# A change to a kernel

A Trainium2 kernel in Tile for eight cores. Each change is traced through the code before it is run; then its result is given, and at the end why.

## The inputs

From the reference program:

~~~python
kernel_name = 'mk_prb_d2_jaxref_r8_26be14'
~~~

The reference program's inputs, by name, type and shape, before any split over the cores:

~~~text
L0_attn_x: bfloat16 [32, 256, 128]
L0_attn_Wq: bfloat16 [128, 128]
L0_attn_bq: bfloat16 [128]
L0_attn_Wk: bfloat16 [128, 128]
L0_attn_bk: bfloat16 [128]
L0_attn_Wv: bfloat16 [128, 128]
L0_attn_bv: bfloat16 [128]
L0_attn_Wo: bfloat16 [128, 128]
L0_attn_bo: bfloat16 [128]
L0_ffn_gate_w: bfloat16 [8, 128]
L0_ffn_wg: bfloat16 [8, 128, 176]
L0_ffn_wu: bfloat16 [8, 128, 176]
L0_ffn_wd: bfloat16 [8, 176, 128]
L0_ffn_swg: bfloat16 [128, 352]
L0_ffn_swu: bfloat16 [128, 352]
L0_ffn_swd: bfloat16 [352, 128]
L1_attn_Wq: bfloat16 [128, 128]
L1_attn_bq: bfloat16 [128]
L1_attn_Wk: bfloat16 [128, 128]
L1_attn_bk: bfloat16 [128]
L1_attn_Wv: bfloat16 [128, 128]
L1_attn_bv: bfloat16 [128]
L1_attn_Wu: bfloat16 [128, 128]
L1_attn_bu: bfloat16 [128]
L1_attn_Wo: bfloat16 [128, 128]
L1_attn_bo: bfloat16 [128]
L1_attn_scale: bfloat16 [128]
L1_ffn_w_router: bfloat16 [8, 128]
L1_ffn_w1: bfloat16 [8, 128, 512]
L1_ffn_b1: bfloat16 [8, 512]
L1_ffn_w2: bfloat16 [8, 512, 128]
L1_ffn_b2: bfloat16 [8, 128]
~~~

## The kernel

This version passes the check below.

~~~python
import numpy as np
import concourse.tile as tile
import concourse.bass as bass
from concourse import mybir
AF = mybir.ActivationFunctionType
ALU = mybir.AluOpType
BF = mybir.dt.bfloat16
F32 = mybir.dt.float32
U32 = mybir.dt.uint32
PSUM = bass.MemoryType.PSUM
ENG = mybir.EngineType
def input_shard_spec():
    return {"L0_attn_x": (("core_a", "core_b", "hbm"), None, None)}
def kernel(tc, ins, outs):
    nc = tc.nc
    NI0 = 11
    H = 512
    const = tc.alloc_tile_pool(name="const", bufs=1)
    work = tc.alloc_tile_pool(name="work", bufs=1)
    wk2 = tc.alloc_tile_pool(name="wk2", bufs=2)
    hp = tc.alloc_tile_pool(name="hp", bufs=12)
    psy = tc.alloc_tile_pool(name="psy", bufs=1, space=PSUM)
    psf = tc.alloc_tile_pool(name="psf", bufs=4, space=PSUM)
    psa = tc.alloc_tile_pool(name="psa", bufs=2, space=PSUM)
    def ff(name):
        return psf.tile([128, H], F32, name=name, tag="ff")
    def ff4(name):
        return psf.tile([128, H], BF, name=name, tag="ff")
    def at(name, shape=(128, H), dt=F32):
        return psa.tile(list(shape), dt, name=name, tag="at")
    order = tc.manual_schedule(engines={ENG.Activation, ENG.PE, ENG.DVE, ENG.Pool})
    order.__enter__()
    nc.scalar.preload_act_table_set("natural_log_exp_and_others")
    ii = np.arange(128)
    tab = np.concatenate([np.eye(128), ii[:, None] // 8 == ii[None, :] // 8, 0.5 * (ii[:, None] // 16 == ii[None, :] // 16),
                          0.5 * (ii[:, None] <= ii[None, :]), np.tile(np.arange(8), (128, 1))], axis=1).astype(np.float32)
    tb = const.tile([128, 520], BF, name="tb")
    tab_d = nc.inline_tensor(tab, name="tab_d")
    nc.gpsimd.dma_start(out=tb[:, 0:128], in_=tab_d[:, 0:128])
    ident, bd8, bd16, tri, iota8 = tb[:, 0:128], tb[:, 128:256], tb[:, 256:384], tb[:, 384:512], tb[:, 512:520]
    xrows = ins["L0_attn_x"].rearrange("b s c -> (b s) c")
    x_sb = [const.tile([128, 4, 128], BF, name="x_sb%d" % h) for h in range(2)]
    for h in range(2):
        nc.sync.dma_start(out=x_sb[h][:].rearrange("p (b u) c -> p b (u c)", b=2), in_=xrows[h * H:(h + 1) * H, :].rearrange("(b p u) c -> p b (u c)", b=2, u=2))
    w0n = const.tile([128, 4, 128], BF, name="w0n")
    for j, n in enumerate(("Wk", "Wv", "Wq", "Wo")):
        nc.sync.dma_start(out=w0n[:, j, :], in_=ins["L0_attn_" + n][:, :])
    grw = const.tile([16, 128], BF, name="grw")
    nc.sync.dma_start(out=grw[0:8, :], in_=ins["L0_ffn_gate_w"][:, :])
    nc.sync.dma_start(out=grw[8:16, :], in_=ins["L1_ffn_w_router"][:, :])
    cb = const.tile([128, 5], F32, name="cb")
    kvb = const.tile([128, 2, 256], BF, name="kvb")
    nc.vector.memset(kvb[:, :, 0:128], 1.0)
    nc.vector.memset(kvb[:, :, 128:256], 0.0)
    ones = const.tile([128, H], BF, name="ones")
    nc.vector.memset(ones[:], 1.0)
    sel = const.tile([128, 128], BF, name="sel")
    nc.vector.memset(sel[:], 0.0)
    nc.vector.memset(sel[0:2, :], 1.0)
    def col(j, n):
        nc.gpsimd.dma_start(out=cb[:, j:j + 1], in_=ins[n][:].unsqueeze(1))
    def rowbc(name):
        t = const.tile([1, 4, 128], BF, name=name + "_r")
        nc.gpsimd.dma_start(out=t[:], in_=ins[name][:].unsqueeze(0).unsqueeze(0).broadcast_to([1, 4, 128]))
        return t
    col(0, "L0_attn_bq")
    nc.gpsimd.dma_start(out=kvb[0:1, :, 0:128], in_=ins["L0_attn_bk"][:].unsqueeze(0).unsqueeze(0).broadcast_to([1, 2, 128]))
    nc.gpsimd.dma_start(out=kvb[0:1, :, 128:256], in_=ins["L0_attn_bv"][:].unsqueeze(0).unsqueeze(0).broadcast_to([1, 2, 128]))
    bo0 = rowbc("L0_attn_bo")
    nc.gpsimd.dma_start(out=tb[:, 128:520], in_=tab_d[:, 128:520])
    col(1, "L1_attn_bq")
    col(2, "L1_attn_bk")
    col(3, "L1_attn_scale")
    swg = const.tile([128, 352], BF, name="swg")
    swu = const.tile([128, 352], BF, name="swu")
    swd = const.tile([128, 3, 128], BF, name="swd")
    wg = const.tile([128, 8 * 176], BF, name="wg")
    wu = const.tile([128, 8 * 176], BF, name="wu")
    wd = const.tile([128, NI0, 128], BF, name="wd")
    nc.sync.dma_start(out=swg[:], in_=ins["L0_ffn_swg"][:, :])
    nc.sync.dma_start(out=swu[:], in_=ins["L0_ffn_swu"][:, :])
    nc.sync.dma_start(out=swd[:, 0:2, :], in_=ins["L0_ffn_swd"][0:256, :].rearrange("(k p) h -> p k h", p=128))
    nc.sync.dma_start(out=swd[0:96, 2, :], in_=ins["L0_ffn_swd"][256:352, :])
    nc.sync.dma_start(out=wg[:].rearrange("c (e i) -> c e i", e=8), in_=ins["L0_ffn_wg"].rearrange("e c i -> c e i"))
    nc.sync.dma_start(out=wu[:].rearrange("c (e i) -> c e i", e=8), in_=ins["L0_ffn_wu"].rearrange("e c i -> c e i"))
    nc.sync.dma_start(out=wd[:], in_=ins["L0_ffn_wd"].rearrange("e (j i) h -> (e j) i h", i=NI0))
    w1n = const.tile([128, 5, 128], BF, name="w1n")
    for j, n in enumerate(("Wq", "Wk", "Wv", "Wu", "Wo")):
        nc.sync.dma_start(out=w1n[:, j, :], in_=ins["L1_attn_" + n][:, :])
    w1 = const.tile([128, 8 * 512], BF, name="w1")
    nc.sync.dma_start(out=w1[:].rearrange("c (e d) -> c e d", e=8), in_=ins["L1_ffn_w1"].rearrange("e c d -> c e d"))
    w2 = const.tile([128, 8, 4, 128], BF, name="w2")
    nc.sync.dma_start(out=w2[:], in_=ins["L1_ffn_w2"].rearrange("e (p k) c -> p e k c", k=4))
    bv1 = rowbc("L1_attn_bv")
    bo1 = rowbc("L1_attn_bo")
    bu1 = const.tile([1, 128], BF, name="bu1")
    nc.gpsimd.dma_start(out=bu1[:], in_=ins["L1_attn_bu"][:].unsqueeze(0))
    b1 = const.tile([128, 8, 4], BF, name="b1")
    nc.sync.dma_start(out=b1[:], in_=ins["L1_ffn_b1"].rearrange("e (p k) -> p e k", k=4))
    b2 = const.tile([8, 128], BF, name="b2")
    nc.gpsimd.dma_start(out=b2[:], in_=ins["L1_ffn_b2"][:, :])
    eps_ln = const.tile([128, 1], F32, name="eps_ln")
    nc.vector.memset(eps_ln[:], 1e-5)
    expo = const.tile([128, 8], F32, name="expo")
    nc.vector.memset(expo[:, 0:4], -0.5)
    nc.vector.memset(expo[:, 4:8], 0.5)
    neg1 = const.tile([128, 1], F32, name="neg1")
    nc.vector.memset(neg1[:], -1.0)
    y0, x1, ws1, wsT, xnT, xmT, q0 = ([None] * 2 for _ in range(7))
    last_act, last_pool = [None], [None]
    def mm(out, lhsT, rhs, start, stop):
        nc.tensor.matmul(out, lhsT, rhs, start=start, stop=stop)
    def st2(t):
        o = (t // 2) * 256 + t % 2
        return slice(o, o + 255, 2)
    def tl(t):
        return slice(t * 128, (t + 1) * 128)
    def stats(src, mv):
        st = wk2.tile([128, 4, 6], F32, name="st")
        for t in range(4):
            nc.vector.bn_stats(out=st[:, t, :], in_=src[:, t, :])
        for t in range(4):
            nc.vector.bn_aggr(out=mv[:, t, :], in_=st[:, t, :])
    def normalise(src, xn, mv, rs):
        for t in range(4):
            nc.vector.tensor_scalar(out=xn[:, t, :], in0=src[:, t, :], scalar1=mv[:, t, 0:1], scalar2=rs[:, t:t + 1], op0=ALU.subtract, op1=ALU.mult)
    def transpose4(src, p):
        for t in range(4):
            nc.tensor.transpose(p[:, tl(t)], src[:, t, :], ident)
        return p
    def route1(lg, pre, n):
        mx = wk2.tile([128, n, 8], F32, name=pre + "mx")
        ix = wk2.tile([128, n, 8], U32, name=pre + "ix")
        for t in range(n):
            nc.vector.max(out=mx[:, t, :], in_=lg[:, t, :])
        for t in range(n):
            nc.vector.max_index(out=ix[:, t, :], in_max=mx[:, t, :], in_values=lg[:, t, :])
        d = wk2.tile([128, n], F32, name=pre + "d")
        nc.vector.tensor_tensor(out=d[:], in0=mx[:, :, 1], in1=mx[:, :, 0], op=ALU.subtract)
        th = wk2.tile([128, n], F32, name=pre + "th")
        nc.scalar.activation(th[:], d[:], AF.Tanh, scale=0.5)
        fx = wk2.tile([128, n, 2], F32, name=pre + "fx")
        nc.vector.tensor_copy(fx[:], ix[:, :, 0:2])
        oh = wk2.tile([128, 2, n, 8], F32, name=pre + "oh")
        for k in range(2):
            nc.vector.tensor_tensor(out=oh[:, k], in0=iota8.unsqueeze(1).broadcast_to([128, n, 8]), in1=fx[:, :, k:k + 1].broadcast_to([128, n, 8]), op=ALU.is_equal)
        return th, oh
    def route2(th, oh, pre, n):
        w = wk2.tile([128, 2, n], F32, name=pre + "w")
        nc.vector.tensor_scalar(out=w[:, 0, :], in0=th[:], scalar1=-0.5, scalar2=0.5, op0=ALU.mult, op1=ALU.add)
        nc.vector.tensor_scalar(out=w[:, 1, :], in0=th[:], scalar1=0.5, scalar2=0.5, op0=ALU.mult, op1=ALU.add)
        den = wk2.tile([128, n], F32, name=pre + "den")
        nc.vector.scalar_tensor_tensor(out=den[:], in0=w[:, 0, :], scalar=1e-20, in1=w[:, 1, :], op0=ALU.add, op1=ALU.add)
        nc.vector.reciprocal(den[:], den[:])
        nc.vector.tensor_tensor(out=w[:], in0=w[:], in1=den[:].unsqueeze(1).broadcast_to([128, 2, n]), op=ALU.mult)
        for k in range(2):
            nc.vector.tensor_tensor(out=oh[:, k], in0=oh[:, k], in1=w[:, k, :].unsqueeze(2).broadcast_to([128, n, 8]), op=ALU.mult)
        ws = wk2.tile([128, n, 8], F32, name=pre + "ws")
        nc.vector.tensor_tensor(out=ws[:], in0=oh[:, 0], in1=oh[:, 1], op=ALU.add)
        return ws
    def spread(ws, pre, n):
        wr = wk2.tile([128, n, 8, 16], BF, name=pre + "wr")
        nc.vector.tensor_copy(wr[:].rearrange("p t e j -> p (t e) j"), ws[:].rearrange("p t e -> p (t e)").unsqueeze(2).broadcast_to([128, n * 8, 16]))
        return wr
    def route3(wr, pre, h=0):
        p = at(pre + "wbp")
        for t in range(4):
            mm(p[:, tl(t)], wr[:, 4 * h + t, :, :].rearrange("p e j -> p (e j)"), ident, True, True)
        wb = work.tile([128, H], BF, name=pre + "wb", bufs=2)
        nc.scalar.activation(wb[:], p[:], AF.Copy)
        return wb
    mv0 = [work.tile([128, 4, 2], F32, name="mv0_%d" % h) for h in range(2)]
    rs0 = [work.tile([128, 4], F32, name="rs0_%d" % h) for h in range(2)]
    xn = [work.tile([128, 4, 128], BF, name="xn%d" % h) for h in range(2)]
    lg0 = work.tile([128, 8, 8], F32, name="lg0")
    xT = work.tile([128, 2, H], BF, name="xT")
    gT = const.tile([128, 48], BF, name="gT")
    wt = psy.tile([128, H], F32, name="wt", tag="y1")
    def warm(n, cols=H):
        for _ in range(n):
            mm(wt[:, 0:cols], ones[:, 0:128], ones[:, 0:cols], True, True)
    warm(6)
    w0 = const.tile([128, 512], BF, name="w0")
    wkv0, wq0, wo0 = w0[:, 0:256], w0[:, 256:384], w0[:, 384:512]
    p = at("w0T", (128, H), BF)
    for j in range(3):
        nc.tensor.transpose(p[:, tl(j)], w0n[:, j, :], ident)
    warm(2)
    for h in range(2):
        stats(x_sb[h], mv0[h])
    for h in range(2):
        nc.scalar.activation(rs0[h][:], mv0[h][:, :, 1], AF.Ln, bias=eps_ln[:])
        nc.scalar.activation(rs0[h][:], rs0[h][:], AF.Exp, scale=-0.5)
        if h == 0:
            nc.scalar.activation(w0[:, 0:384], p[:, 0:384], AF.Copy)
    for h in range(2):
        normalise(x_sb[h], xn[h], mv0[h], rs0[h])
        xnT[h] = work.tile([128, H], BF, name="xnT%d" % h)
        px, pt = at("xnTp", (128, H), BF), at("xTp", (128, H), BF)
        for t in range(4):
            nc.tensor.transpose(px[:, tl(t)], xn[h][:, t, :], ident)
            if h == 1:
                nc.tensor.transpose(pt[:, tl(t)], x_sb[h][:, t, :], ident)
        nc.vector.tensor_copy(xnT[h][:], px[:])
        if h == 0:
            transpose4(x_sb[h], pt)
            warm(2, 384)
        nc.scalar.activation(xT[:, h, :], pt[:], AF.Copy)
    gst = work.tile([16, 6], F32, name="gst")
    gmv = work.tile([16, 2], F32, name="gmv")
    nc.vector.bn_stats(out=gst[:], in_=grw[:])
    nc.vector.bn_aggr(out=gmv[:], in_=gst[:])
    gc = work.tile([16, 128], F32, name="gc")
    nc.vector.tensor_scalar(out=gc[:], in0=grw[:], scalar1=gmv[:, 0:1], scalar2=None, op0=ALU.subtract)
    ghl = work.tile([16, 2, 128], BF, name="ghl")
    nc.vector.tensor_copy(ghl[:, 0, :], gc[:])
    nc.vector.tensor_tensor(out=ghl[:, 1, :], in0=gc[:], in1=ghl[:, 0, :], op=ALU.subtract)
    qe, ke, kt, vt, qp, kvp = ([None] * 2 for _ in range(6))
    nc.vector.tensor_scalar(out=cb[:, 4:5], in0=cb[:, 0:1], scalar1=1.0, scalar2=None, op0=ALU.add)
    for h in range(2):
        qe[h] = work.tile([128, H], BF, name="qe%d" % h)
        ke[h] = work.tile([128, 4, 128], BF, name="ke%d" % h)
        kt[h] = work.tile([128, 4, 128], BF, name="kt%d" % h)
        vt[h] = work.tile([128, 4, 128], BF, name="vt%d" % h)
        q0[h] = work.tile([128, H], BF, name="q0_%d" % h)
        if h == 1:
            gps = at("gps", (128, 48), BF)
            nc.tensor.transpose(gps[:, 0:16], ghl[:, 0, :], tb[0:16, 0:16])
            nc.tensor.transpose(gps[:, 16:32], ghl[:, 1, :], tb[0:16, 0:16])
            nc.tensor.transpose(gps[:, 32:48], grw[:], tb[0:16, 0:16])
            nc.vector.tensor_copy(gT[:], gps[:])
        qp[h] = ff("qp")
        mm(qp[h][:], wq0, xnT[h][:], True, True)
        nc.scalar.activation(qe[h][:], qp[h][:], AF.Exp, bias=cb[:, 0:1])
        nc.vector.tensor_scalar(out=qe[h][:], in0=qe[h][:], scalar1=1.0, scalar2=None, op0=ALU.min)
        nc.vector.scalar_tensor_tensor(out=q0[h][:], in0=qp[h][:], scalar=cb[:, 4:5], in1=qe[h][:], op0=ALU.add, op1=ALU.max)
        for u in range(2):
            kvp = ff("kvp") if h == 0 else psy.tile([128, H], F32, name="kvp", tag="y%d" % u)
            us = slice(2 * u, 2 * u + 2)
            mm(kvp[:], sel[:], kvb[:], True, False)
            for k in range(2):
                mm(kvp[:, 256 * k:256 * k + 256], xnT[h][:, tl(2 * u + k)], wkv0, False, k == 1)
            v3 = kvp[:].rearrange("p (t f) -> p t f", t=2)
            nc.scalar.activation(ke[h][:, us, :], v3[:, :, 0:128], AF.Exp, bias=neg1[:])
            nc.scalar.activation(vt[h][:, us, :], v3[:, :, 128:256], AF.Copy)
            nc.vector.scalar_tensor_tensor(out=kt[h][:, us, :], in0=ke[h][:, us, :], scalar=1.0, in1=v3[:, :, 0:128], op0=ALU.min, op1=ALU.max)
    qx = [const.tile([128, 8, H], BF, name="qx%d" % h) for h in range(2)]
    nc.gpsimd.memset(qx[0][:], 0.0)
    silu = nc.scalar.preload_act_table_set("silu_and_others")
    order.__exit__(None, None, None)
    w1T = const.tile([128, 512], BF, name="w1T")
    wq1, wk1, wv1, wu1 = (w1T[:, tl(j)] for j in range(4))
    wo1 = const.tile([128, 128], BF, name="wo1")
    wb0 = [None] * 2
    def gate():
        lp = at("lp", (128, 8, 8))
        for t in range(8):
            c = xT[:, t // 4, tl(t % 4)]
            mm(lp[:, t, :], c, gT[:, 0:8], True, False)
            mm(lp[:, t, :], c, gT[:, 16:24], False, True)
        for h in range(2):
            nc.vector.tensor_tensor(out=lg0[:, 4 * h:4 * h + 4, :], in0=lp[:, 4 * h:4 * h + 4, :], in1=rs0[h][:].unsqueeze(2).broadcast_to([128, 4, 8]), op=ALU.mult)
        th, oh = route1(lg0, "r0", 8)
        wr = spread(route2(th, oh, "r0", 8), "r0", 8)
        yield
        for h in range(2):
            wb0[h] = route3(wr, "r0", h)
        yield
    def open0(h):
        y0[h] = psy.tile([128, 4, 128], F32, name="y0_%d" % h, tag="y%d" % h)
        mm(y0[h][:], ident, x_sb[h][:], True, False)
        mm(y0[h][:], ones[0:1, 0:128], bo0[:], False, False)
    def attn0(h):
        p = at("kvT", (128, 2, 128))
        for b in range(2):
            for u in range(2):
                mm(p[:, b, :], vt[h][:, 2 * b + u, :], kt[h][:, 2 * b + u, :], u == 0, u == 1)
        kvm = wk2.tile([128, 2, 128], BF, name="kvm")
        nc.vector.tensor_tensor(out=kvm[:], in0=p[:], in1=bd8.unsqueeze(1).broadcast_to([128, 2, 128]), op=ALU.mult)
        yield
        p = at("mp", (128, 2, 128))
        for b in range(2):
            mm(p[:, b, :], kvm[:, b, :], wo0, True, True)
        mo = wk2.tile([128, 2, 128], BF, name="mo")
        nc.scalar.activation(mo[:], p[:], AF.Copy)
        yield
        for t in range(4):
            mm(y0[h][:, t, :], q0[h][:, tl(t)], mo[:, t // 2, :], False, False)
        yield
    def weights0():
        p = at("woT0", (128, 128), BF)
        nc.tensor.transpose(p[:], w0n[:, 3, :], ident)
        nc.scalar.activation(wo0, p[:], AF.Copy)
        yield
    def weights1():
        p = at("w1T", (128, H), BF)
        transpose4(w1n, p)
        nc.scalar.activation(w1T[:], p[:], AF.Copy)
        yield
        p = at("woT", (128, 128), BF)
        nc.tensor.transpose(p[:], w1n[:, 4, :], ident)
        nc.vector.tensor_scalar(out=wo1[:], in0=p[:], scalar1=cb[:, 3:4], scalar2=0.5, op0=ALU.mult, op1=ALU.mult)
        yield
    def norm1(h):
        x1[h] = work.tile([128, 4, 128], F32, name="x1_%d" % h)
        nc.scalar.activation(x1[h][:], y0[h][:], AF.Copy)
        mv = work.tile([128, 4, 2], F32, name="mv1_%d" % h)
        rs = work.tile([128, 4], F32, name="rs1_%d" % h)
        stats(x1[h], mv)
        nc.vector.tensor_scalar(out=rs[:], in0=mv[:, :, 1], scalar1=1e-5, scalar2=None, op0=ALU.add)
        nc.gpsimd.tensor_tensor(out=rs[:], in0=rs[:], in1=expo[:, 0:4], op=ALU.pow)
        yield
        xm = work.tile([128, 4, 128], BF, name="xm%d" % h)
        normalise(x1[h], xm, mv, rs)
        yield
        p = transpose4(xm, at("xmTp", (128, H), BF))
        xmT[h] = work.tile([128, H], BF, name="xmT%d" % h)
        xo, xi = xmT[h][:].rearrange("c (b p u) -> c b u p", b=2, u=2), p[:].rearrange("c (b u p) -> c b u p", b=2, u=2)
        nc.scalar.activation(xo, xi, AF.Copy)
        yield
    qk1, vu1 = [None] * 2, [None] * 2
    def qk(h):
        pq = [ff("qk%d" % j) for j in range(2)]
        for j, w in enumerate((wq1, wk1)):
            mm(pq[j][:], w, xmT[h][:], True, True)
        fill = at("fill")
        for _ in range(4 + 4 * h):
            mm(fill[:], ident, xmT[h][:], True, True)
        ee = [wk2.tile([128, H], BF, name="ee%d" % j) for j in range(2)]
        for j in range(2):
            last_act[0] = nc.scalar.activation(ee[j][:], pq[j][:], AF.Exp, bias=cb[:, 1 + j:2 + j]).ins
        qk1[h] = [work.tile([128, H], BF, name="qk%d_%d" % (j, h)) for j in range(2)]
        for j in range(2):
            nc.vector.tensor_scalar(out=ee[j][:], in0=ee[j][:], scalar1=1.0, scalar2=-1.0, op0=ALU.min, op1=ALU.add)
            nc.vector.scalar_tensor_tensor(out=qk1[h][j][:], in0=pq[j][:], scalar=cb[:, 1 + j:2 + j], in1=ee[j][:], op0=ALU.add, op1=ALU.max)
            if j == 0:
                for e in range(8):
                    nc.sync.dma_start(out=qx[h][16 * e:16 * e + 16, e, :], in_=qk1[h][0][16 * e:16 * e + 16, :])
    def router1(h):
        lp = at("lp1", (128, 4, 8))
        for t in range(4):
            mm(lp[:, t, :], xmT[h][:, st2(t)], gT[:, 40:48], True, True)
        lg = wk2.tile([128, 4, 8], F32, name="lg1")
        nc.vector.tensor_copy(lg[:], lp[:])
        th, oh = route1(lg, "r1", 4)
        yield
        ws1[h] = route2(th, oh, "r1", 4)
        wsb = wk2.tile([128, 4, 8], BF, name="wsb")
        nc.vector.tensor_copy(wsb[:], ws1[h][:])
        yield
        p = at("wsTp")
        for t in range(4):
            mm(p[0:8, tl(t)], wsb[:, t, :], ident, True, True)
        wsT[h] = work.tile([8, H], BF, name="wsT%d" % h)
        nc.scalar.activation(wsT[h][:], p[0:8, :], AF.Copy)
        yield
    def vu(h):
        p = at("vp", (128, 4, 128))
        mm(p[:], ones[0:1, 0:128], bv1[:], True, False)
        for t in range(4):
            mm(p[:, t, :], xmT[h][:, tl(t)], wv1, False, t == 3)
        tv = wk2.tile([128, 4, 128], BF, name="tv")
        nc.scalar.activation(tv[:], p[:], AF.Tanh, scale=0.5)
        v1 = work.tile([128, 4, 128], BF, name="v1_%d" % h)
        nc.vector.scalar_tensor_tensor(out=v1[:], in0=tv[:], scalar=1.0, in1=p[:], op0=ALU.add, op1=ALU.mult)
        yield
        p = at("up1")
        mm(p[:], bu1[:], ones[0:1, :], True, False)
        mm(p[:], wu1, xmT[h][:], False, True)
        tu = wk2.tile([128, H], BF, name="tu")
        nc.scalar.activation(tu[:], p[:], AF.Tanh, scale=0.5)
        u1 = work.tile([128, H], BF, name="u1_%d" % h)
        nc.vector.scalar_tensor_tensor(out=u1[:], in0=tu[:], scalar=1.0, in1=p[:], op0=ALU.add, op1=ALU.mult)
        vu1[h] = (v1, u1)
        yield
    def attn1(h):
        (q1, k1), (v1, u1) = qk1[h], vu1[h]
        p = at("kTp", (128, 2, 128), BF)
        for b in range(2):
            nc.tensor.transpose(p[:, b, :], k1[:, tl(2 * b)], ident)
        kk = wk2.tile([128, 2, 128], BF, name="kk")
        nc.vector.tensor_copy(kk[:], p[:])
        yield
        p = at("sp", (128, 2, 128))
        for b in range(2):
            mm(p[:, b, :], kk[:, b, :], v1[:, 2 * b, :], True, True)
        s1 = wk2.tile([128, 2, 128], BF, name="s1")
        nc.vector.tensor_tensor(out=s1[:], in0=p[:], in1=bd16.unsqueeze(1).broadcast_to([128, 2, 128]), op=ALU.mult)
        yield
        en = [None] * 4
        def energy(t, g):
            p = at("ep", (128, 4, 128))
            mm(p[:], k1[:, tl(t)], qx[h][:, 4 * g:4 * g + 4, tl(t)], True, True)
            if g == 0:
                en[t] = wk2.tile([128, 8, 128], BF, name="en")
            o, mask = en[t][:, 4 * g:4 * g + 4, :], tri.unsqueeze(1).broadcast_to([128, 4, 128])
            if h == 0 and g == 0 and t % 2 == 0:
                er = wk2.tile([128, 4, 128], BF, name="er")
                nc.scalar.activation(er[:], p[:], AF.Copy)
                nc.gpsimd.tensor_tensor(out=o, in0=er[:], in1=mask, op=ALU.mult)
            else:
                nc.vector.tensor_tensor(out=o, in0=p[:], in1=mask, op=ALU.mult)
        osb = work.tile([128, 4, 128], F32, name="osb%d" % h)
        ss = work.tile([128, 4], F32, name="ss%d" % h)
        def values(t):
            op = at("op", (128, 128))
            odd = t % 2 == 1
            if odd:
                mm(op[:], q1[:, tl(t)], s1[:, t // 2, :], True, False)
            for e in range(8):
                es = slice(16 * e, 16 * e + 16)
                mm(op[:, es], en[t][:, e, :], v1[:, t, es], not odd, (not odd) or e == 7)
            nc.vector.tensor_copy(osb[:, t, :], op[:])
            sq = hp.tile([128, 128], BF, name="sq")
            nc.scalar.activation(sq[:], op[:], AF.Square, accum_out=ss[:, t:t + 1])
        for t in range(4):
            energy(t, 0)
            yield
            energy(t, 1)
            yield
            if t > 0:
                values(t - 1)
                yield
        values(3)
        ri = work.tile([128, 4], F32, name="ri%d" % h)
        nc.vector.tensor_scalar(out=ri[:], in0=ss[:], scalar1=1.0 / 128.0, scalar2=None, op0=ALU.mult)
        nc.gpsimd.tensor_tensor(out=ri[:], in0=ri[:], in1=expo[:, 4:8], op=ALU.pow)
        yield
        nc.vector.tensor_scalar(out=ri[:], in0=ri[:], scalar1=1e-8, scalar2=None, op0=ALU.add)
        nc.vector.reciprocal(ri[:], ri[:])
        on = wk2.tile([128, 4, 128], BF, name="on")
        for t in range(4):
            nc.vector.tensor_scalar(out=on[:, t, :], in0=osb[:, t, :], scalar1=ri[:, t:t + 1], scalar2=None, op0=ALU.mult)
        yield
        p = transpose4(on, at("otp", (128, H), BF))
        g1 = wk2.tile([128, H], BF, name="g1")
        nc.vector.tensor_tensor(out=g1[:], in0=p[:], in1=u1[:], op=ALU.mult)
        yield
        p = at("pj", (128, 4, 128))
        mm(p[:], ones[0:1, 0:128], bo1[:], True, False)
        for t in range(4):
            mm(p[:, t, :], wsT[h][:, tl(t)], b2[:], False, False)
            mm(p[:, t, :], g1[:, st2(t)], wo1[:], False, t == 3)
        nc.vector.tensor_tensor(out=x1[h][:], in0=p[:], in1=x1[h][:], op=ALU.add)
        yield
    def chunk0(h, n):
        i = n - 3
        if i >= 0:
            m = 128
            lw, uw, dw = wg[:, i::NI0], wu[:, i::NI0], wd[:, i, :]
        else:
            m = 128 if n < 2 else 96
            lw, uw, dw = swg[:, n * 128:n * 128 + m], swu[:, n * 128:n * 128 + m], swd[0:m, n, :]
        gp, up = ff("gp"), ff("up")
        mm(gp[0:m, :], lw, xnT[h][:], True, True)
        mm(up[0:m, :], uw, xnT[h][:], True, True)
        sg = hp.tile([128, H], BF, name="sg")
        last_act[0] = nc.scalar.activation(sg[0:m, :], gp[0:m, :], AF.Silu).ins
        hu = hp.tile([128, H], BF, name="hu")
        if i >= 0:
            uv = up
            if h == 1 and i in (4, 6, 8):
                uv = hp.tile([128, H], BF, name="us")
                nc.scalar.activation(uv[:], up[:], AF.Copy)
            nc.vector.tensor_tensor(out=hu[:], in0=uv[:], in1=sg[:], op=ALU.mult)
            hh = hp.tile([128, H], BF, name="hh")
        else:
            us = hp.tile([128, H], BF, name="us")
            nc.scalar.activation(us[0:m, :], up[0:m, :], AF.Copy)
            nc.gpsimd.tensor_tensor(out=hu[0:m, :], in0=us[0:m, :], in1=sg[0:m, :], op=ALU.mult)
            hh = hu
        def weigh():
            if i >= 0:
                eng = nc.vector if i >= NI0 - 2 or i % 3 == 1 else nc.gpsimd
                w = eng.tensor_tensor(out=hh[:], in0=hu[:], in1=wb0[h][:], op=ALU.mult).ins
                if eng is nc.gpsimd:
                    last_pool[0] = w
        def down():
            for t in range(4):
                mm(y0[h][:, t, :], hh[0:m, tl(t)], dw, False, n == 13 and t == 3)
        return weigh, down
    hs, eo = {}, [None]
    obs = [[work.tile([128, 4, 128], BF, name="ob0")], [work.tile([128, 2, 128], BF, name="ob1_%d" % j) for j in range(2)]]
    def chunk1(h, i):
        e, k = i // 4, i % 4
        up = ff("up2")
        o = e * 512 + k
        mm(up[:], w1[:, o:o + 509:4], xmT[h][:], True, True)
        sg = hp.tile([128, H], BF, name="sg")
        last_act[0] = nc.scalar.activation(sg[:], up[:], AF.Gelu, bias=b1[:, e, k:k + 1]).ins
        hs[h, i] = sg
    def down1(h, e, t):
        if t == 0:
            eo[0] = psy.tile([128, 4, 128], F32, name="eo", tag="y%d" % (e % 2))
        p = eo[0]
        for k in range(4):
            mm(p[:, t, :], hs[h, 4 * e + k][:, st2(t)], w2[:, e, k, :], k == 0, k == 3)
        if t == 3:
            for t in range(4):
                nc.vector.scalar_tensor_tensor(out=(obs[h][0] if e == 7 else x1[h])[:, t, :], in0=p[:, t, :], scalar=ws1[h][:, t, e:e + 1], in1=x1[h][:, t, :], op0=ALU.mult, op1=ALU.add)
    def open_last():
        for j in range(2):
            eo.append(at("el", (128, 2, 128)))
            mm(eo[1 + j][:], sel[32:33, :], ones[32:33, 0:256], True, False)
    def last1(k):
        for t in range(4):
            mm(eo[1 + t // 2][:, t % 2, :], hs[1, 28 + k][:, st2(t)], w2[:, 7, k, :], False, k == 3 and t % 2 == 1)
        if k == 3:
            for t in range(4):
                nc.vector.scalar_tensor_tensor(out=obs[1][t // 2][:, t % 2, :], in0=eo[1 + t // 2][:, t % 2, :], scalar=ws1[1][:, t, 7:8], in1=x1[1][:, t, :], op0=ALU.mult, op1=ALU.add)
    def finish(h, n=1):
        F = H // n
        orows = outs[0].rearrange("b s c -> (b s) c").rearrange("(r h b p u) c -> h b p r (u c)", r=8, h=2, b=2, u=2)
        for j in range(n):
            every = work.tile([128, 8, F], BF, name="every%d_%d" % (h, j))
            with tc.collective(replica_groups=[list(range(8))], shared_outs=[every[:]], sems=1) as cc:
                (recv,) = cc.sems
                cc.remote_dma_broadcast_einops(every[:], obs[h][j][:].rearrange("p t c -> p (t c)"), remote_sem=recv, repeat="R p f -> S p R f")
                cc.wait_inc(recv, 16, acquire=[every[:]])
            for b in range(2 // n):
                nc.sync.dma_start(out=orows[h, j + b], in_=every[:, :, 256 * b:256 * b + 256])
    LAG0, LAG1 = 5, 7
    steps = {}
    def put(f, *slots):
        g = f() if callable(f) else f
        for n in slots:
            steps.setdefault(n, []).append(g)
    n0, n1 = norm1(0), norm1(1)
    r0, r1 = router1(0), router1(1)
    v0, v1 = vu(0), vu(1)
    gt = gate()
    put(gt, 0, 5)
    put(weights0(), 0)
    put(attn0(0), 1, 3, 5)
    put(attn0(1), 6, 8, 10)
    put(weights1(), 7, 9)
    put(n0, 19, 23, 26)
    put(r0, 29, 31, 37)
    put(v0, 29, 30)
    put(n1, 33, 37, 40)
    put(r1, 54, 58, 64)
    put(v1, 55, 60)
    slots1 = {0: (34, 36, 37, 38, 39, 41, 42, 43, 45, 46, 47, 48, 49, 51, 53, 59, 62),
              1: (61, 63, 64, 65, 66, 67, 68, 69, 70, 71, 72, 73, 74, 76, 79, 83, 86)}
    KX = 22
    order = tc.manual_schedule(engines={ENG.PE})
    order.__enter__()
    ctx = tc.issue_after(silu.ins)
    ctx.__enter__()
    pend, raw = [], []
    for n in range(94):
        if n < 28:
            weigh, down = chunk0(n // 14, n % 14)
            pend.append((n, down))
            raw.append(weigh)
        elif n < 92:
            if n == 28 or n == 28 + KX:
                ctx.__exit__(None, None, None)
                with tc.issue_after(last_act[0]):
                    nc.scalar.preload_act_table_set("exp_and_others")
                    qk(n // 50)
                ctx = tc.issue_after(last_act[0])
                ctx.__enter__()
                nc.scalar.preload_act_table_set("gelu_and_others")
                if n == 28:
                    with tc.issue_after(last_pool[0]):
                        nc.gpsimd.memset(qx[1][:], 0.0)
            chunk1((n - 28) // 32, (n - 28) % 32)
        for h in range(2):
            if n == 1 + h:
                open0(h)
            if n == slots1[h][0]:
                put(attn1(h), *slots1[h])
        for g in steps.get(n, ()):
            next(g, None)
        if n >= 5:
            for weigh in raw:
                weigh()
            raw = []
        if pend and n - pend[0][0] >= LAG0:
            pend.pop(0)[1]()
        m = n - 28 - LAG1
        if 0 <= m < 32:
            down1(0, m // 4, m % 4)
            if m == 31:
                finish(0)
        m = n - 60 - (LAG1 - 1)
        if 0 <= m < 24:
            down1(1, m // 4, m % 4)
        for t in {90: (0, 1), 91: (2, 3)}.get(n, ()):
            down1(1, 6, t)
        if n == 89:
            open_last()
        for k in {91: (0,), 92: (1, 2), 93: (3,)}.get(n, ()):
            last1(k)
    finish(1, 2)
    ctx.__exit__(None, None, None)
    order.__exit__(None, None, None)
    for p in (psa, psf, psy, hp, wk2, work, const):
        p.release()
~~~

## The check

Each version is built for the chip and then run in the instruction-level simulator with its race detector on. The run must end, and the outputs must be finite and agree with the reference within bounds. A version can fail by a data race, a semaphore race, a deadlock, NaN or inf, wrong values, a read of memory that it has not written, or a refusal by the build. The simulator fills memory that was never written with NaN and refuses most reads of bytes that still belong to an earlier tile. Tile gives a tile its slot at its first write; tiles of one tag take their slots in the order in which the code first writes them, while other ready work may be reordered; a deadlock over slots is found when the kernel is built.

## Change 1, to the kernel above

~~~diff
--- before.py
+++ after.py
@@ -511,14 +511,15 @@
     def finish(h, n=1):
         F = H // n
         orows = outs[0].rearrange("b s c -> (b s) c").rearrange("(r h b p u) c -> h b p r (u c)", r=8, h=2, b=2, u=2)
+        every = [work.tile([128, 8, F], BF, name="every%d_%d" % (h, j)) for j in range(n)]
+        with tc.collective(replica_groups=[list(range(8))], shared_outs=[e[:] for e in every], sems=n) as cc:
+            for e, o, recv in zip(every, obs[h], cc.sems):
+                cc.remote_dma_broadcast_einops(e[:], o[:].rearrange("p t c -> p (t c)"), remote_sem=recv, repeat="R p f -> S p R f")
+            for e, recv in zip(every, cc.sems):
+                cc.wait_inc(recv, 16, acquire=[e[:]])
         for j in range(n):
-            every = work.tile([128, 8, F], BF, name="every%d_%d" % (h, j))
-            with tc.collective(replica_groups=[list(range(8))], shared_outs=[every[:]], sems=1) as cc:
-                (recv,) = cc.sems
-                cc.remote_dma_broadcast_einops(every[:], obs[h][j][:].rearrange("p t c -> p (t c)"), remote_sem=recv, repeat="R p f -> S p R f")
-                cc.wait_inc(recv, 16, acquire=[every[:]])
             for b in range(2 // n):
-                nc.sync.dma_start(out=orows[h, j + b], in_=every[:, :, 256 * b:256 * b + 256])
+                nc.sync.dma_start(out=orows[h, j + b], in_=every[j][:, :, 256 * b:256 * b + 256])
     LAG0, LAG1 = 5, 7
     steps = {}
     def put(f, *slots):
@@ -584,14 +585,14 @@
             down1(0, m // 4, m % 4)
             if m == 31:
                 finish(0)
-        m = n - 60 - (LAG1 - 1)
+        m = n - 60 - (LAG1 - 2)
         if 0 <= m < 24:
             down1(1, m // 4, m % 4)
-        for t in {90: (0, 1), 91: (2, 3)}.get(n, ()):
+        for t in {89: (0, 1), 90: (2, 3)}.get(n, ()):
             down1(1, 6, t)
         if n == 89:
             open_last()
-        for k in {91: (0,), 92: (1, 2), 93: (3,)}.get(n, ()):
+        for k in {91: (0, 1), 92: (2,), 93: (3,)}.get(n, ()):
             last1(k)
     finish(1, 2)
     ctx.__exit__(None, None, None)
~~~

### Trace

1. The diff, hunk by hunk.
 - `finish`: the `every` tiles become a list made before one collective with `sems=n`. All broadcasts are issued first, then all waits, then the stores. This touches `every%d_%d`, `obs[h]` and the collective semaphores.
 - Main loop, h=1 lag: `m = n - 60 - (LAG1 - 1)` becomes `(LAG1 - 2)`, so m = n-65 instead of n-66. This touches `eo[0]`, tags `y0`/`y1`, `hs[1, ...]`, `ws1[1]` and `x1[1]`.
 - `down1(1, 6, t)` moves from n=90/91 to n=89/90.
 - `last1(k)` moves from 91:(0), 92:(1,2), 93:(3) to 91:(0,1), 92:(2), 93:(3).

2. `finish(0)`, n=1. F=512, `obs[0]` has one tile and `cc.sems` one entry. The zip runs once: one broadcast, then `cc.wait_inc(recv, 16, acquire=[e[:]])`, then two stores at `orows[0, 0+b]` from columns 0:256 and 256:512. This is the same sequence as before.

3. `finish(1, 2)`. F=256, and `obs[1]` holds two tiles of [128, 2, 128], each 256 columns after the rearrange. Can one wait be met by the other broadcast's increments? Each pair takes its own `recv` from `cc.sems`, so each wait counts only its own broadcast. The inner name `e` shadows nothing used later in `finish`, and `o` is likewise local. The names `every1_0` and `every1_1` and their sizes are unchanged, so space does not grow. How the collective treats two entries in `shared_outs` is not in the printed lines; the argument accepts a list, as the old `[every[:]]` shows.

4. Are the h=1 stationary operands written in time? `chunk1(1, i)` runs at n=60+i, before the down calls in the same trip. `down1(1, e, t)` runs at n=65+4e+t and reads `hs[1, 4e..4e+3]`, the last made at n=63+4e. For e=0, t=0 that is n=65 against n=63. For e=5, t=3 it is n=88 against n=83. All are written first.

5. Ring `sg`, 12 slots. For h=0 the oldest chunk of expert e is made at 28+4e and last read at 38+4e, within 11 trips. For h=1 the span is 60+4e to 68+4e, 9 trips. Neither exceeds 12, so no slot cycle follows.

6. `ws1[1]` is set by `put(r1, 54, 58, 64)` at its second step, n=58. Its first h=1 use in `down1` comes at n=68 (e=0, t=3). `x1[1]` exists from n=33. The update in `attn1(1)` at slot 86 is an addition in place on the same tile, so its position among the expert additions does not change the sum, and the tile dependency orders it.

7. Now the seam between the halves. The h=0 call uses `m = n - 28 - LAG1`, that is n-35, for 0 <= m < 32. It covers n=35..66, with m=31 at n=66. The h=1 call used to begin at n=66, after that last h=0 call in code order. It now begins at n=65. Does anything shared between the two calls stay valid across trips? `eo[0]` is a single cell: `if t == 0: eo[0] = psy.tile(...)`, then `p = eo[0]`.

8. Trip by trip:
 - n=63: m=28, `down1(0, 7, 0)`. `eo[0]` becomes tile A, tag `y1`, and A[:,0,:] is written.
 - n=64: `down1(0, 7, 1)` writes A[:,1,:]. The h=1 m is -1.
 - n=65: `down1(0, 7, 2)` writes A[:,2,:]. The h=1 m is 0, so `down1(1, 0, 0)` runs with t==0 and sets `eo[0]` to tile B, tag `y0`. Its four matmuls write B[:,0,:] only.
 - n=66: m=31, `down1(0, 7, 3)` takes `p = eo[0]`, which is B and not A. Its matmuls write B[:,3,:] from `hs[0, 28+k]`. Then t==3 runs the four `scalar_tensor_tensor` calls, reading `p[:, t, :]` for t=0..3 into `obs[0][0]`.

9. Who has written B[:,1,:] and B[:,2,:] by then? `down1(1, 0, 1)` comes later in trip n=66, after `finish(0)`, and `down1(1, 0, 2)` comes at n=67. No earlier line writes those columns under B. With `bufs=1` on psy, B takes the slot of the previous `y0` tile, the e=6 tile of h=0, whose last reads were issued at n=62. Columns 128:384 of that bank still carry the earlier tile's bytes. VectorE reads them at t=1 and t=2.

10. Could reordering put B's later writes before those reads? `down1(1, 0, 1)` is traced after the read, so it is ordered behind it as a write after a read. PE is also under `manual_schedule`, in code order. No line closes the suspicion.

11. Does a start flag hide it? `k == 0` starts each group in its own columns. By the Trainium skill's PSUM page, `first_mm` clears written-bits over the whole bank but not the data, and bytes the matmul does not write keep their old data. So columns 1 and 2 are not supplied by the t=0 or t=3 matmuls.

12. The consequence apart from the read: tile A with experts 7's first three token groups is never consumed, and `obs[0][0]`[:,0,:] would use h=1's product. That is wrong in value too, but it comes with or after the illegal read: the t=0 read is of written bytes, and t=1 follows directly.

13. Later seams. For h=1, e=6 runs at n=89 (t=0,1) and n=90 (t=2,3), after e=5 ended at n=88, so no call crosses it. `open_last` at n=89 appends `eo[1]` and `eo[2]` and leaves `eo[0]` alone. `last1` at n=91 with k=0,1 reads `hs[1, 28]` and `hs[1, 29]`, made at n=88 and 89. k=2 at n=92 needs n=90, and k=3 at n=93 needs n=91. All exist. The e=6 sums are traced at n=90, before the last step reads `x1[1]` at n=93.

14. Weighing. The collective rewrite and the tail moves hold up on the printed lines. The one-trip shift makes `down1(1, 0, 0)` replace `eo[0]` while h=0's last expert still has a call to make, on every schedule. The first symptom forecast is the read of B's columns 1 and 2, which still belong to the earlier `y0` tile; wrong values stand behind it.

Verdict before the run: it reads memory that it has not written, or goes out of bounds (chance of passing: 3 in 100).

### Result

The version read memory that it had not written, or went out of bounds.

~~~text
concourse.bass_interp.WorkerFailure: Worker process crashed during simulation: 1 (exit code 1), 2 (exit code 1), 3 (exit code 1), 4 (exit code 1), 5 (exit code 1), 6 (exit code 1), 7 (exit code 1), 8 (exit code 1)
Worker 1 raised RuntimeError: Attempt to read data for psum tensor eo_1564 (id: 164) accessed memory that's potentially conflicting with
- eo_1462 (line 494, id: 149)
(The other workers' errors are in this exception's `raised`, and on stderr.)
~~~

## Trying a fix

Steps 8 and 9 found it: `eo_1564` is the tile called B there, and `eo_1462`, from line 494, likely the earlier `y0` tile whose bytes remain. The open tile must be kept per half, so that `down1(0, 7, 3)` at n=66 still finds its own.

~~~diff
--- before.py
+++ after.py
@@ -480,5 +480,5 @@
                 mm(y0[h][:, t, :], hh[0:m, tl(t)], dw, False, n == 13 and t == 3)
         return weigh, down
-    hs, eo = {}, [None]
+    hs, eo, cur = {}, [None], [None] * 2
     obs = [[work.tile([128, 4, 128], BF, name="ob0")], [work.tile([128, 2, 128], BF, name="ob1_%d" % j) for j in range(2)]]
     def chunk1(h, i):
@@ -492,6 +492,6 @@
     def down1(h, e, t):
         if t == 0:
-            eo[0] = psy.tile([128, 4, 128], F32, name="eo", tag="y%d" % (e % 2))
-        p = eo[0]
+            cur[h] = psy.tile([128, 4, 128], F32, name="eo", tag="y%d" % (e % 2))
+        p = cur[h]
         for k in range(4):
             mm(p[:, t, :], hs[h, 4 * e + k][:, st2(t)], w2[:, e, k, :], k == 0, k == 3)
~~~

With `cur[h]`, the call at n=66 writes and reads the expert 7 tile in `y1`, while the h=1 tile opened at n=65 sits in `y0`, free since the reads traced at n=62. The next `y1` tile is first written at n=69, after the reads at n=66, so no slot cycle arises. The PSUM total is unchanged. What remains is the untested collective with two semaphores, which the crash may have hidden; each wait has its own count and buffer. Chance of passing: 88 in 100.

The patched version passed the check.

The run confirms that a separate `cur[h]` for each half removes the illegal read, and that nothing behind it fails in the simulator; the patched version was not run on a chip. The patch cures the fault and gives up nothing of the change: the shifted trips and the joint collective stay. By the code, restoring `LAG1 - 1` would also mend it (not run), but takes back the shift. No run tested the collective hunk alone.

## Why change 1 failed

The rule comes from the code: a cell shared by both halves is safe only if no call of one half rebinds it between the other half's binding of a tile and its last use of that tile through the cell. Before the change the lag `LAG1 - 1` protected it: h=1 began at n=66, after h=0's last call in that trip.

On a chip the change would do harm (not run): by the code, `obs[0][0]` would combine h=1's expert-0 product and stale bytes.

The trace in hindsight. Step 8 decided it, running the trips through the single cell, and step 9 named the two unwritten column groups and the earlier `y0` tile. The message bears out the conflict with an earlier `eo` tile and names no columns. Steps 4 and 5 hold on a recount. Step 3 left open how the collective takes two entries in `shared_outs`; the patched version keeps that form and passed, so the simulator accepts it. Step 12's wrong values have the same cause as the read, and the patch removes that cause. One clause of step 12 is false: the wrong value in `obs[0][0][:, 0, :]` does not come with or after the illegal read, since in code order the t=0 call stands before the t=1 call that reads the unwritten bytes.

To carry over. When a lag is shortened so that two loops overlap in the same trip, check every single mutable cell that carries the current tile between calls: find the last call of the old loop and the first of the new one that rebinds it.
